# A change to a kernel

A Trainium2 kernel in raw Bass. Each change is traced through the code before it is run; then its result is given, and at the end why.

## The inputs

From the reference program:

~~~python
kernel_name = 'mk_seq_preln_d2_jaxref_r8_7bec94'
~~~

The reference program's inputs, by name, type and shape:

~~~text
L0_attn_hidden_states: float32 [2, 512, 256]
L0_attn_k_cache: float32 [2, 512, 16, 16]
L0_attn_v_cache: float32 [2, 512, 16, 16]
L0_attn_cos: float32 [2, 512, 16]
L0_attn_sin: float32 [2, 512, 16]
L0_attn_Wq: float32 [256, 256]
L0_attn_Wk: float32 [256, 256]
L0_attn_Wv: float32 [256, 256]
L0_attn_Wo: float32 [256, 256]
L0_attn_Wg: float32 [256, 256]
L0_attn_Wb: float32 [256, 16]
L0_attn_conv_wq: float32 [256, 4]
L0_attn_conv_wk: float32 [256, 4]
L0_attn_conv_wv: float32 [256, 4]
L0_attn_norm_w: float32 [16]
L0_ffn_gate_w: float32 [8, 256]
L0_ffn_expert_fc1: float32 [8, 176, 256]
L0_ffn_expert_fc2: float32 [8, 176, 256]
L0_ffn_expert_proj: float32 [8, 256, 176]
L0_ffn_shared_fc1: float32 [704, 256]
L0_ffn_shared_fc2: float32 [704, 256]
L0_ffn_shared_proj: float32 [256, 704]
L0_ffn_shared_gate_w: float32 [1, 256]
L1_attn_Wqkv: float32 [256, 2560]
L1_attn_Wo: float32 [2048, 256]
L1_ffn_gate_w: float32 [16, 256]
L1_ffn_w_gate: float32 [16, 176, 256]
L1_ffn_w_up: float32 [16, 176, 256]
L1_ffn_w_down: float32 [16, 256, 176]
~~~

## The kernel

This version passes the check below. Parts that the changes do not touch are left out, as marked.

~~~python
from contextlib import ExitStack
import numpy as np
import concourse.bass as bass
from concourse import mybir
P = 128
BATCH, SEQ, DIM = 2, 512, 256
TOK = BATCH * SEQ
NT = TOK // P
KD = DIM // P
HALF = TOK // 2
EPS = 1e-5
H0, D0, CONV = 16, 16, 4
CH = 16
NCH = SEQ // CH
HH = P // D0
# ... lines 16 to 44 left out
    def by(self, instruction, k=1):
        self.n += k
        return instruction.then_inc(self.sem, k)
def build(nc, io):
    ctx = ExitStack()
    with ctx:
# ... lines 51 to 58 left out
        ident = sb("ident", [P, P])
# ... lines 60 to 73 left out
        arena = sb("arena", [P, ARENA])
# ... lines 75 to 87 left out
        class Norm:
# ... lines 89 to 114 left out
            def pe_turn(self, pe, half):
                pe.wait_ge(ln_xn, 4 * (half + 1))
                for k in range(KD):
                    q = half * KD + k
                    for j in range(4):
                        mm = nc.tensor.transpose(bank[q][:, j * P:(j + 1) * P],
                                                 xn[:, half * 4 + j, k * P:(k + 1) * P], ident[:])
                    mm.then_inc(ln_tp, 1)
        norm = Norm()
        rest = make_rest(nc, io, sem, sb, arena, bank, dict(
            x_sb=x_sb, xn=xn, xnT=xnT, ident=ident, causal_t=causal_t, stats=stats, mv=mv, std=std, rstd=rstd,
            eps_ln=eps_ln, warm=warm, rw=rw, tri=tri, w0=w0, s_xres=s_xres, s_const=s_const, n_const=n_const,
            ln_st=ln_st, ln_mv=ln_mv, ln_rs=ln_rs, ln_std=ln_std, ln_xn=ln_xn, ln_tp=ln_tp, ln_xT=ln_xT))
        attn0 = make_attn0(nc, io, sem, sb, arena, bank, rest, dict(
            warm=warm, xnT=xnT, xn=xn, ident=ident, headmask=headmask, w0=w0, wo0=wo0, conv_w=conv_w, norm_w=norm_w,
# ... lines 130 to 133 left out
        def _(sp):
            for j in range(2):
                sp.dma_start(x_sb[:, 2 * j:2 * j + 2, :], io["x"][:, 2 * j:2 * j + 2, :]).then_inc(s_x[j].sem, 16)
            sp.dma_start(ident[:], io["ident"]).then_inc(s_id.sem, 16)
# ... lines 138 to 174 left out
def make_rest(nc, io, sem, sb, arena, bank, g):
    warm, spare = g["warm"], iter(range(2, 10))
    x_sb, xn, xnT, ident, causal_t, stats, mv, std, rstd, eps_ln, rw, tri, w0 = (
        g[n] for n in ("x_sb", "xn", "xnT", "ident", "causal_t", "stats", "mv", "std", "rstd", "eps_ln", "rw", "tri", "w0"))
# ... lines 179 to 232 left out
    py = [at(8192 + DIM * i, DIM) for i in range(NY)]
# ... lines 234 to 314 left out
    HT = P // 2
# ... lines 316 to 369 left out
    s_pl, s_pf, s_tab, s_zf, s_rows, s_we = (sem(f"ds_{n}") for n in ("pl", "pf", "tab", "zf", "rows", "we"))
# ... lines 371 to 392 left out
    class Rest:
# ... lines 394 to 417 left out
        def ln_turn(self, pe, e):
            pe.wait_ge(ln_xn, NT + 2 * e + 2)
            for k in range(KD):
                for i, n in enumerate(LN[e]):
                    mm = nc.tensor.transpose(LN_BANK[e][:, (2 * k + i) * P:(2 * k + i + 1) * P],
                                             self.normed(e, n)[:, k * P:(k + 1) * P], ident[:])
# ... lines 424 to 451 left out
        def route_a(self, dve, r):
# ... lines 453 to 457 left out
            nc.vector.tensor_tensor(c.lg[:], ps, c.sm[:, 0, :].unsqueeze(2).to_broadcast([P, 4, E]),
# ... lines 459 to 471 left out
        def route_soft(self, dve, r):
# ... lines 473 to 477 left out
            step(dve, nc.vector.tensor_tensor(c.ex[:], c.ex[:], c.sm[:, 1, :].unsqueeze(2).to_broadcast([P, 4, E]), ALU.mult))
        def both_ways(self, r):
            E, c = MOE[RT[r][0]][0], scr[r]
            return c.ex.unsqueeze(2).to_broadcast([P, 4, E, E]), c.ex.unsqueeze(3).to_broadcast([P, 4, E, E])
# ... lines 482 to 488 left out
        def route_ties(self, dve, r):
# ... lines 490 to 492 left out
            self.step(dve, nc.vector.tensor_tensor(eqf, eqf, tri[s][:].unsqueeze(1).to_broadcast([P, 4, E * E]), ALU.mult))
# ... lines 494 to 517 left out
        def cw_turn(self, pe):
            _, _, bk = RT[3]
            pe.wait_ge(s_cw, 1)
            for l in range(4):
                mm = nc.tensor.transpose(bk[0:E1, l * P:(l + 1) * P], scr[3].cw[:, l, :], ident[:])
# ... lines 523 to 527 left out
        def places1(self, pe, h):
# ... lines 529 to 532 left out
            for l in range(3):
                mm = nc.tensor.matmul(bk[:, E1 * (l + 1):4 * E1].rearrange("p (t e) -> p t e", e=E1), ones[:],
                                      c.mk[:, l:l + 1, :].to_broadcast([P, 3 - l, E1]),
# ... lines 536 to 547 left out
        def rows1_index(self, dve, h):
            c, step = scr[2 + h], self.step
            bc = lambda a, n: a.unsqueeze(1).to_broadcast([P, E1, n])
            dve.wait_ge(s_pl, RD1[h])
            step(dve, nc.vector.tensor_tensor(c.over, c.cnt.unsqueeze(2).to_broadcast([P, E1, 8]), bc(c_edge1[:], 8), ALU.is_gt))
# ... lines 553 to 556 left out
            step(dve, nc.vector.tensor_tensor(c.pos, c.pos,
                                              c.dl.unsqueeze(1).to_broadcast([P, 4, E1]), ALU.add))
            nc.vector.scalar_tensor_tensor(out=xa[h][:, :, DIM:XW], in0=c.lg[:], scalar=float(HALF),
                                           in1=tokid[:].unsqueeze(2).to_broadcast([P, 4, E1]),
# ... lines 561 to 571 left out
        def rows1_edges(self, dve, h):
            c, step = scr[2 + h], self.step
            for o in (0, NP1):
                s_r.by(nc.vector.tensor_tensor(c.ge[:, o:o + NP1, :], c_row1[:, o:o + NP1].unsqueeze(2).to_broadcast([P, NP1, E1]),
                                               c.dl.unsqueeze(1).to_broadcast([P, NP1, E1]), ALU.is_ge))
# ... lines 577 to 582 left out
        def rows1_owner(self, dve, h):
# ... lines 584 to 586 left out
            for u in range(2):
                q = slice(u * HR, (u + 1) * HR)
                s_r.by(nc.vector.tensor_tensor(oh[h][q], ej[q, u, :].unsqueeze(2).to_broadcast([HR, NP1, E1]),
                                               c_exp1[q].unsqueeze(1).to_broadcast([HR, NP1, E1]), ALU.is_equal))
# ... lines 591 to 601 left out
        def pair_turn(self, pe, J):
# ... lines 603 to 605 left out
            for k in range(KD):
                mm = nc.tensor.transpose(p_x[:, k * P:(k + 1) * P], xr[:, J % NX, k * P:(k + 1) * P], ident[:])
# ... lines 608 to 625 left out
        def pair_hidden(self, pe, J):
# ... lines 627 to 631 left out
            for q in range(2):
                mm = nc.tensor.transpose(p_h[0:HB, q * P:(q + 1) * P], ph[:, J % 2, q * HB:(q + 1) * HB], ident[:])
# ... lines 634 to 727 left out
        def places(self, pe, r):
# ... lines 729 to 737 left out
            for l in range(3):
                mm = nc.tensor.matmul(bk[:, o + E * (l + 1):o + 32].rearrange("p (t e) -> p t e", e=E), ones[:],
                                      dp.mk[:, r, l:l + 1, :].to_broadcast([P, 3 - l, E]),
                                      start=False, stop=(r == 0 and l == 2), skip_group_check=True)
            if r == 1:
                mm = nc.tensor.matmul(bk[:, o:o + 32].rearrange("p (t e) -> p t e", e=E), ones[:],
                                      dp.mks[:, 0:1, :].to_broadcast([P, 4, E]), start=False, stop=True, skip_group_check=True)
# ... lines 745 to 748 left out
        def place_read(self, dve, r):
            dve.wait_ge(s_pf, r + 1)
            ps = bank[7][:, 32 * r:32 * r + 32].rearrange("p (t e) -> p t e", e=8)
            nc.vector.tensor_tensor(dp.pos[:, r, :, :], ps, c_base[:].unsqueeze(1).to_broadcast([P, 4, 8]),
# ... lines 753 to 769 left out
        def block_table(self, dve):
            E, step = MOE[0][0], self.step
            bc = lambda a: a.unsqueeze(1).to_broadcast([P, E, E])
            step(dve, nc.vector.tensor_tensor(dp.over, bank[7][:, 64:64 + E].unsqueeze(2).to_broadcast([P, E, E]), bc(c_edge[:]),
# ... lines 774 to 778 left out
            row = c_row[:].unsqueeze(2).to_broadcast([P, NB, E])
            step(dve, nc.vector.tensor_tensor(dp.ge, row, dp.ce.unsqueeze(1).to_broadcast([P, NB, E]), ALU.is_ge))
            step(dve, nc.vector.tensor_reduce(dp.ej, dp.ge, AX.X, ALU.add))
            step(dve, nc.vector.tensor_tensor(dp.ge, dp.ge, dp.nb.unsqueeze(1).to_broadcast([P, NB, E]), ALU.mult))
# ... lines 783 to 788 left out
        def place_back(self, dve):
# ... lines 790 to 793 left out
            step(dve, nc.vector.tensor_tensor(v(dp.gp), v(dp.pos), dp.dl.unsqueeze(1).to_broadcast([P, 8, E]), ALU.add))
# ... lines 795 to 802 left out
        def block_turn(self, pe, j):
# ... lines 804 to 808 left out
            for k in range(KD):
                mm = nc.tensor.transpose(b_x[:, k * P:(k + 1) * P], xg[:, j % 3, k * P:(k + 1) * P], ident[:])
# ... lines 811 to 825 left out
        def block_hidden(self, pe, j):
# ... lines 827 to 831 left out
            for q in range(2):
                mm = nc.tensor.transpose(b_h[0:HB, q * P:(q + 1) * P], bh[:, j % 2, q * HB:(q + 1) * HB], ident[:])
# ... lines 834 to 912 left out
        def load_cb(self, sp, M):
# ... lines 914 to 917 left out
            for a, b, e in pieces[M]:
                src = cw_dram[e:e + 1, c0:c0 + n].to_broadcast([b - a, n])
# ... lines 920 to 943 left out
        def sp(self, sp, attn0):
# ... lines 945 to 949 left out
            zeros = attn0.zeros.unsqueeze(1).to_broadcast([P, 13, DIM])
# ... lines 951 to 988 left out
            for n in range(NH):
# ... lines 990 to 1003 left out
                if 2 <= n < 10:
                    q = n - 2
                    sp.dma_start(rows1[0].rearrange("(a p) d -> p a d", p=P)[:, 4 * q:4 * q + 4, :],
                                 zr.unsqueeze(1).to_broadcast([P, 4, XW])).then_inc(s_zf, 16)
# ... lines 1008 to 1034 left out
        def pool(self, pool):
# ... lines 1036 to 1071 left out
            for n in range(NH):
                pool.wait_ge(s_ex, n + 1)
                for o, gap in ((0, 512), (P_OFF[3], P)):
                    blocks = pr[:, o:o + 2 * gap].rearrange("p (a n) -> p a n", a=2)[:, :, 0:P]
                    nc.gpsimd.tensor_tensor(blocks, blocks, causal_t[:].unsqueeze(1).to_broadcast([P, 2, P]),
# ... lines 1077 to 1130 left out
        def down(self, pe, M, attn0):
# ... lines 1132 to 1142 left out
            rows = slice(0, HT if thin(M) else P)
            for j in range(n // P):
                l = c0 // P + j
                mm = nc.tensor.matmul(Y[s][half][l // 2][:, (l % 2) * DIM:(l % 2 + 1) * DIM],
                                      (hh, hh1)[s][rows, M % 3, j * P:(j + 1) * P], (w_dn, w_dn1)[s][rows, slot_of(M), :],
# ... lines 1148 to 1184 left out
        def turn(self, pe, n):
            for pair in range(2):
                pe.wait_ge(s_on, n * 2 + 1 + pair)
                for t in range(2):
                    o = (pair * 2 + t) * P
                    mm = nc.tensor.transpose(b_o[pair][:, t * P:(t + 1) * P], on[:, o:o + P], ident[:])
# ... lines 1191 to 1511 left out
        def dve(self, dve, attn0):
# ... lines 1513 to 1573 left out
            for n in range(NH):
# ... lines 1575 to 1600 left out
                for pair in range(2):
# ... lines 1602 to 1605 left out
                    nc.vector.tensor_tensor(on[:, pair * 2 * P:(pair + 1) * 2 * P].rearrange("p (t d) -> p t d", t=2),
                                            o[:, :, 0:DH],
                                            rc[:, 2 * pair:2 * pair + 2].unsqueeze(2).to_broadcast([P, 2, DH]),
# ... lines 1609 to 1694 left out
def make_attn0(nc, io, sem, sb, arena, bank, rest, g):
    xnT, xn, ident, headmask, w0, wo0, conv_w, norm_w = (
        g[n] for n in ("xnT", "xn", "ident", "headmask", "w0", "wo0", "conv_w", "norm_w"))
# ... lines 1698 to 1707 left out
    XO = 10240 + 2 * XYW
    comp = at(XO, 4096).rearrange("p (g j u) -> p g j u", g=2, j=CH)
    qk = at(XO + 4096, 4096).rearrange("p (a t y) -> p a t y", a=KD, y=2)
    qn_, kc = qk[:, :, :, 0], qk[:, :, :, 1]
    vc = at(6144, 2048).rearrange("p (a t) -> p a t", a=KD)
    ftc = at(XO + 4096, 4096).rearrange("p (u y r) -> p u y r", u=P, y=2)
    NP = KD * BATCH * (SEQ + CONV - 1)
    sq = [at(XO + 8192 + NP * t, 2048).rearrange("p (a t) -> p a t", a=KD) for t in range(2)]
# ... lines 1716 to 1728 left out
    hdiag = sb("hdiag", [P, 4, D0])
    seed = w0f[:, 1024:1280]
# ... lines 1731 to 1746 left out
    hmc = lambda h: headmask[:, h * D0:h * D0 + 1]
    hm8 = headmask[:].rearrange("p (h x) -> p h x", x=D0)[:, :, 0]
# ... lines 1749 to 1754 left out
    s_siq = sem("a0_siq")
    s_siv = sem("a0_siv")
    s_sqk = sem("a0_sqk")
    s_sqq = sem("a0_sqq")
# ... lines 1759 to 1785 left out
    s_ft = sem("a0_ft")
    s_fta = sem("a0_fta")
# ... lines 1788 to 1855 left out
    class Attn0:
# ... lines 1857 to 1859 left out
        def sp(self, sp):
            sp.wait_ge(s_qz, 1)
            sp.wait_ge(s_qc, 1)
            for q in range(4):
                for j in range(4):
                    o = q % 2 * 64 + j * D0
                    sp.dma_start(qx[32 * j:32 * j + D0, q, :], qc[o:o + D0, q // 2, :]).then_inc(s_qx, 16)
        def pe(self, pe):
# ... lines 1868 to 1884 left out
            def betas(half):
                for n in range(4 * half, 4 * half + 4):
                    for k in range(KD):
                        mm = nc.tensor.matmul(bank[0][:, n * H0:(n + 1) * H0], xnT[:, k, n * P:(n + 1) * P],
                                              w0[:, B_, k, ::D0], start=(k == 0), stop=(k == KD - 1),
# ... lines 1890 to 1899 left out
            def grams(a, t):
# ... lines 1901 to 1903 left out
                pe.wait_ge(s_siq, a + 1)
# ... lines 1905 to 1916 left out
            def turn_k(i):
                for j in range(4):
                    m = 4 * i + j
                    n, a = m // 2, m % 2
                    mm = nc.tensor.transpose(bank[1 + i % 2][:, j * P:(j + 1) * P], kc[:, a, n * P:(n + 1) * P], ident[:])
# ... lines 1922 to 1937 left out
            sums(sq[0], s_sqk, bank[3], s_ssk, (0,))
# ... lines 1939 to 1941 left out
            sums(sq[0], s_sqk, bank[3], s_ssk, (1,))
# ... lines 1943 to 1948 left out
            nc.tensor.transpose(bank[3][:, 0:P], wn[:], ident[:]).then_inc(s_wt, 1)
            def turn_u(i):
# ... lines 1951 to 1955 left out
                for j in range(4):
                    mm = nc.tensor.transpose(bank[4 + i % 4][:, j * P:(j + 1) * P], comp[:, g2, j0 + j, :], ident[:])
# ... lines 1958 to 1968 left out
            for i in range(4):
                for j in range(4):
                    m = 4 * i + j
                    n, a = m // 2, m % 2
                    mm = nc.tensor.transpose(bank[i][:, j * P:(j + 1) * P], vc[:, a, n * P:(n + 1) * P], ident[:])
# ... lines 1974 to 2001 left out
            def turn_ft(i):
# ... lines 2003 to 2006 left out
                for r in range(4):
                    mm = nc.tensor.transpose((bank[6] if i == 7 and r >= 2 else b_ft[i % 3])[:, r * P:(r + 1) * P],
                                             ful[y][:, r0 + r, :, :].rearrange("p c j -> p (c j)"), ident[:])
                mm.then_inc(s_ft, 1)
            turn_ft(0)
            sums(sq[1], s_sqq, bank[6], s_ssq)
# ... lines 2013 to 2049 left out
            for h in range(2):
                nc.tensor.matmul(sacc[h][:, 0:256], ident[:], seed, start=True, stop=False, skip_group_check=True)
# ... lines 2052 to 2101 left out
        def fin_turn(self, pe, t):
# ... lines 2103 to 2107 left out
            for j in range(4):
                mm = nc.tensor.transpose(b_fin[:, j * P:(j + 1) * P], fsq[:, j * P:(j + 1) * P], ident[:])
# ... lines 2110 to 2115 left out
                for k in range(KD):
                    mm = nc.tensor.matmul(b_fin[:, b * DIM:(b + 1) * DIM], fyt[:, (b * 2 + k) * P:(b * 2 + k + 1) * P],
                                          wo0[:, k, :], start=(k == 0), stop=(k == KD - 1), skip_group_check=True)
            if 1 in batches:
                mm.then_inc(s_fo, 1)
        def act(self, act):
            act.wait_ge(s_cst.sem, g["n_cst"])
            def pads(q):
                t, a, b = PROJ[q]
                act.wait_ge(s_pp, q + 1)
                nc.scalar.activation((kpre, qpre, vc)[t][:, a, b * SEQ:(b + 1) * SEQ], proj_bank(q)[:], ACT.Copy,
                                     scale=conv_w[:, t, a, CONV - 1:CONV]).then_inc(s_pe, 1)
            def kb(e):
                a, t = e // 4, e % 4
                if e % 4 == 0:
                    act.wait_ge(s_sik, a + 1)
                if e >= 3:
                    act.wait_ge(s_gr, 2 * (e - 3) + 2)
                for h in KBA:
                    ins = nc.scalar.activation(
                        kbd[e % 3][:, :, :, h, :],
                        kc[:, a, :].rearrange("p (b t c j) -> p b t c j", b=BATCH, t=4, c=8)[:, :, t, :, :],
                        ACT.Copy, scale=hmc(h))
                ins.then_inc(s_kba, 1)
            def silu_k(a):
                act.wait_ge(s_cv, (9, 18)[a])
                nc.scalar.activation(kc[:, a, :], kpre[:, a, :], ACT.Silu).then_inc(s_sik, 1)
            def silu_q(a):
                act.wait_ge(s_cv, (12, 24)[a])
                nc.scalar.activation(qn_[:, a, :], qpre[:, a, :], ACT.Silu).then_inc(s_siq, 1)
            def silu_v(a):
                act.wait_ge(s_cvv, 6 * (a + 1))
                nc.scalar.activation(vc[:, a, :], vc[:, a, :], ACT.Silu).then_inc(s_siv, 1)
            nc.scalar.activation(warm[:, 1:2], warm[:, 0:1], ACT.Silu)
            pads(0)
            pads(1)
            g["norm"].act_turn(act, 1)
            for q in range(2, 5):
                pads(q)
            silu_k(0)
            pads(5)
            kb(0)
            silu_q(0)
            pads(6)
            kb(1)
            pads(7)
            pads(8)
            silu_k(1)
            kb(2)
            silu_q(1)
            kb(3)
            pads(9)
            kb(4)
            pads(10)
            kb(5)
            act.wait_ge(s_b, 2)
            nc.scalar.activation(beta[:], bank[0][:, 0:P], ACT.Sigmoid).then_inc(s_bs, 1)
            pads(11)
            kb(6)
            kb(7)
            silu_v(0)
            act.wait_ge(s_wt, 1)
            nc.scalar.copy(wul[:], bank[3][:, 0:P]).then_inc(s_wul, 1)
            silu_v(1)
            for i in range(8):
                j0, g2 = i // 2 * 4, i % 2
                act.wait_ge(s_ua, i + 1)
                nc.scalar.copy(pul[:, j0:j0 + 4, 4 * g2:4 * g2 + 4, :].rearrange("p j c i -> p j (c i)"),
                               bank[4 + i % 4][:].rearrange("p (j x y) -> p j x y", j=4, y=2)[:, :, :, 0]).then_inc(s_uz, 1)
                if g2:
                    act.wait_ge(s_uz, 3 * (i // 2) + 2)
                    if i == 1:
                        act.wait_ge(s_pz, 3)
                    for j in range(j0, j0 + 4):
                        ins = nc.scalar.copy(ful[1][:, j:CH, :, j].rearrange("p r c -> p c r"), pul[:, j, :, j:CH])
                    ins.then_inc(s_uz, 1)
            for i in range(4):
                act.wait_ge(s_vt, i + 1)
                nc.scalar.copy(rt[:, 2 * i:2 * i + 2, :, D0:32].rearrange("p n h d -> p (n h) d"),
                               bank[i][:].rearrange("p (m d) -> p m d", d=D0)).then_inc(s_siv, 1)
# ... lines 2196 to 2204 stand in the diff
                act.wait_ge(s_g, i + 1)
                nc.scalar.activation(gate[:, 2 * i:2 * i + 2, :].rearrange("p n c -> p (n c)"), bank[i % 2][:],
                                     ACT.Sigmoid).then_inc(s_ge, 1)
            def ft_out(i):
                y, r0, n = i % 2, i // 2 * 4, 2 if i == 7 else 4
                act.wait_ge(s_ft, i + 1)
                nc.scalar.copy(ftc[:, :, y, r0:r0 + n].rearrange("p u r -> p r u"),
                               b_ft[i % 3][:, 0:n * P].rearrange("p (r u) -> p r u", r=n)).then_inc(s_fta, 1)
            for a in range(KD):
                for u in range(2):
                    ins = nc.scalar.copy(qc[:, a, :].rearrange("p (n v u x) -> p n v u x", n=NT, v=2, u=2)[:, :, :, u, :],
                                         qn_[:, a, :].rearrange("p (n u v x) -> p n u v x", n=NT, v=2, u=2)[:, :, u, :, :])
            ins.then_inc(s_qc, 1)
            act.wait_ge(s_qc, 1)
            for i in range(3):
                ft_out(i)
            gates(0)
            gates(1)
            ft_out(3)
            gates(2)
            ft_out(4)
            gates(3)
            for i in range(5, 8):
                ft_out(i)
            def spread(i):
                t, b, hh = fi_of(i)
                u0 = (b * 4 + t) * 16 + hh * 8
                if i == 0:
                    act.wait_ge(s_fta, 8)
                    act.wait_ge(s_el, el_n + 3)
                    act.wait_ge(s_cvv, 12)
                    act.wait_ge(s_ssq, 1)
                if i >= 3:
                    act.wait_ge(s_xy, i - 2)
                src = ftc[:, u0:u0 + 8, :, :].rearrange("p u y r -> p (u y) r")
                for c in spread_of(i)[1]:
                    ins = nc.scalar.activation(ftbd[i % 3].rearrange("p h y c r -> p (h y) c r")[:, :, place_c(c), :], src,
                                               ACT.Copy, scale=hmc(c))
                ins.then_inc(s_sda, 1)
            def xye(i):
                act.wait_ge(s_xy, i + 1)
                if i == 0:
                    act.wait_ge(s_sz, 1)
                if i >= 8:
                    act.wait_ge(s_uo[0], 8 * (i // 4 - 1))
                    act.wait_ge(s_uo[1], 8 * (i // 4 - 1))
                nc.scalar.copy(xy_x(i), xy_from(i, 0)).then_inc(s_xya, 1)
            for i in range(4):
                spread(i)
            for i in range(4):
                xye(i)
            spread(4)
            act.wait_ge(s_one, 1)
            for c in range(NCH):
                t, c8, par, u, s = c // 8, c % 8, c % 2, c // 4, c // 2 % 2
                if c < NCH - 1:
                    for h in range(2):
                        act.wait_ge(s_uo[h], c + 1)
                        if c == 0:
                            act.wait_ge(s_sz, 2)
                        if c >= 1:
                            act.wait_ge(s_su[h], c)
                        rows = slice(s * 32, s * 32 + 32)
                        src = uo[h][s][rows, 0:256].rearrange("p (j b n) -> p j b n", j=2, b=2)[:, :, 0, :]
                        dst = ub[s][rows, 2 * h:2 * h + 2, 0:64]
                        if par:
                            ins = nc.scalar.activation(dst, src, ACT.Copy, scale=evod[rows, 1:2])
                        else:
                            ins = nc.scalar.copy(dst, src)
                        ins.then_inc(s_uba[h], 1)
                if c == NCH - 1:
                    rest.exps(act, 0)
                if par:
                    for h in range(2):
                        act.wait_ge(s_uo[h], c + 1)
                        if c8 == 1 and t >= 2:
                            act.wait_ge(s_fy, 2 * (t - 2) + 1)
                        for b in range(BATCH):
                            o = b * 64 + (1 - s) * 32
                            pr = c8 // 2
                            ins = nc.scalar.copy(
                                fin[t % 2].rearrange("p (b q n) -> p b q n", b=2, q=4)[pr * 32:pr * 32 + 32, b, 2 * h:2 * h + 2, :],
                                uo[h][s][o:o + 32, 0:256].rearrange("p (j b n) -> p j b n", j=2, b=2)[:, :, b, :])
                        ins.then_inc(s_oe[h], 1)
                if par == 0 and c < 24:
                    xye(4 + c // 2)
                if par == 0 and 5 + c // 2 < NFI:
                    spread(5 + c // 2)
                if t and c8 == 2:
                    self.act_std(act, t - 1)
                if t and c8 == 5:
                    self.act_turn(act, t - 1)
                if c in (20, 25):
                    rest.ln_std(act, (c - 20) // 5)
                if c in (24, 27):
                    if c == 24:
                        act.wait_ge(s_g, 4)
                    rest.ln_evac(act, (c - 24) // 3)
        def act_std(self, act, t):
            act.wait_ge(s_fss, 2 * t + 2)
            nc.scalar.activation(fst[1], fst[0], ACT.Sqrt).then_inc(s_fsd, 1)
        def act_turn(self, act, t):
            act.wait_ge(s_ftt, t + 1)
            nc.scalar.copy(fyt, b_fin[:]).then_inc(s_fte, 1)
        def pool(self, pool):
            pool.memset(place[:], 0.0).then_inc(s_pz, 1)
            pool.wait_ge(g["ln_xn"], 8)
            pool.memset(xyf, 0.0).then_inc(s_sz, 1)
            pool.wait_ge(s_pz, 1)
            pool.wait_ge(s_cst.sem, g["n_cst"])
            pool.wait_ge(g["s_id"].sem, 16)
            nc.gpsimd.tensor_copy(place[:, :, 0:D0], ident[:].rearrange("p (h d) -> p h d", d=D0)).then_inc(s_one, 1)
            for e in range(8):
                a, t = e // 4, e % 4
                pool.wait_ge(s_sik, a + 1)
                if e >= 3:
                    pool.wait_ge(s_gr, 2 * (e - 3) + 2)
                for h in KBP:
                    ins = nc.gpsimd.tensor_scalar(
                        kbd[e % 3][:, :, :, h, :],
                        kc[:, a, :].rearrange("p (b t c j) -> p b t c j", b=BATCH, t=4, c=8)[:, :, t, :, :],
                        hmc(h), 1.0, ALU.mult, ALU.mult)
                ins.then_inc(s_kbp, 1)
                if e in (3, 5):
                    a = (e - 3) // 2
                    pool.wait_ge(s_sik, a + 1)
                    nc.gpsimd.tensor_tensor(sq[0][:, a, :], kc[:, a, :], kc[:, a, :], ALU.mult).then_inc(s_sqk, 1)
            pool.wait_ge(s_gr, 12)
            pool.memset(ful[0], 0.0).then_inc(s_pz, 1)
            pool.wait_ge(s_gr, 14)
            pool.memset(ful[1], 0.0).then_inc(s_pz, 1)
            pool.wait_ge(s_pz, 3)
            for r in range(CH):
                ins = pool.memset(ful[0][:, r, :, r:r + 1], 1.0)
            ins.then_inc(s_pz, 1)
            pool.wait_ge(s_const.sem, n_const)
            for k in range(KD):
                nc.gpsimd.tensor_scalar(wo0[:, k, :], wo0[:, k, :], norm_w[:, 0:1], 1.0, ALU.mult, ALU.mult).then_inc(s_one, 1)
            pool.wait_ge(s_ut, 8)
            pool.memset(at(XO, 4096), 0.0).then_inc(s_qz, 1)
            nc.gpsimd.memset(hdiag[:], 0.0).then_inc(s_pz, 1)
            nc.gpsimd.memset(seed, 0.0).then_inc(s_pz, 1)
            pool.wait_ge(s_pz, 6)
# ... lines 2348 to 2358 stand in the diff
            pool.wait_ge(s_srk, 2)
            pool.wait_ge(s_b, 2)
            pool.wait_ge(s_g, 4)
            pool.memset(ubf, 0.0).then_inc(s_sz, 1)
            pool.memset(place[:], 0.0).then_inc(s_sz, 1)
            def spread(i):
                t, b, hh = fi_of(i)
                u0 = (b * 4 + t) * 16 + hh * 8
                if i == 0:
                    pool.wait_ge(s_fta, 8)
                    pool.wait_ge(s_el, el_n + 3)
                    pool.wait_ge(s_cvv, 12)
                    pool.wait_ge(s_ssq, 1)
                if i >= 3:
                    pool.wait_ge(s_xy, i - 2)
                src = ftc[:, u0:u0 + 8, :, :].rearrange("p u y r -> p (u y) r")
                for c in spread_of(i)[2]:
                    ins = nc.gpsimd.tensor_scalar(ftbd[i % 3].rearrange("p h y c r -> p (h y) c r")[:, :, place_c(c), :], src,
                                                  hmc(c), 1.0, ALU.mult, ALU.mult)
                ins.then_inc(s_sdp, 1)
            def finish_sq(t):
                o = fin[t % 2]
                pool.wait_ge(s_oe[0], 4 * t + 4)
                pool.wait_ge(s_oe[1], 4 * t + 4)
                if t:
                    pool.wait_ge(s_ftt, t)
                nc.gpsimd.tensor_tensor(fsq, o, o, ALU.mult).then_inc(s_fsq, 1)
            def finish_y(t):
                o = fin[t % 2]
                pool.wait_ge(s_fri, t + 1)
                ov = o.rearrange("p (n d) -> p n d", d=D0)
                nc.gpsimd.tensor_tensor(fsq.rearrange("p (n d) -> p n d", d=D0), ov,
                                        fst[2].unsqueeze(2).to_broadcast([P, 32, D0]), ALU.mult).then_inc(s_fy, 1)
                pool.wait_ge(s_fy, 2 * t + 1)
                v = fsq.rearrange("p (b c) -> p b c", b=2)
                nc.gpsimd.tensor_tensor(v, v, gate[:].rearrange("p (b t) c -> p b t c", b=2)[:, :, t, :],
                                        ALU.mult).then_inc(s_fy, 1)
            def scale_v(t):
                pool.wait_ge(s_siv, KD + 4)
                for b in range(BATCH):
                    n = b * 4 + t
                    ins = nc.gpsimd.tensor_tensor(rt[:, n, :, D0:32], rt[:, n, :, D0:32],
                                                  wz[:, n * H0:(n + 1) * H0].unsqueeze(2).to_broadcast([P, H0, D0]), ALU.mult)
                ins.then_inc(s_rv, 1)
            for i in range(NFI):
                spread(i)
                if i in (3, 5, 7):
                    scale_v((i - 1) // 2)
                if i in (10, 14):
                    finish_sq((i - 10) // 4)
                if i in (12, 15):
                    finish_y((i - 12) // 3)
            for t in range(2, 4):
                finish_sq(t)
                finish_y(t)
        def dve(self, dve):
            def taps(q):
                t, a, b = PROJ[q]
                sig, base = (s_cv, 3 * q) if q < 8 else (s_cvv, 3 * (q - 8))
                dst = (kpre, qpre, vc)[t][:, a, b * SEQ:(b + 1) * SEQ]
                dve.wait_ge(s_pe, q + 1)
                for tap in range(CONV - 1):
                    back = CONV - 1 - tap
                    if tap:
                        dve.wait_ge(sig, base + tap)
                    nc.vector.scalar_tensor_tensor(out=dst[:, back:], in0=proj_bank(q)[:, 0:SEQ - back],
                                                   scalar=conv_w[:, t, a, tap:tap + 1], in1=dst[:, back:],
                                                   op0=ALU.mult, op1=ALU.add).then_inc(sig, 1)
            dve.wait_ge(s_cst.sem, g["n_cst"])
            par = headmask[:].rearrange("p (q s x) -> p s q x", s=2, x=D0)[:, :, :, 0]
            nc.vector.tensor_reduce(evod[:], par, AX.X, ALU.add).then_inc(s_w, 1)
            def cmp_(gi):
                a, t, b = gi // 8, gi // 2 % 4, gi % 2
                u0 = (b * 4 + t) * H0 + a * 8
                dve.wait_ge(s_gr, gi + 1)
                nc.vector.tensor_copy(comp[:, :, :, u0:u0 + 8].rearrange("p g j h -> p g h j"),
                                      bank[4 + gi % 4][:, 0:256].rearrange("p (g h j) -> p g h j", g=2, h=8)).then_inc(s_cmp, 1)
            def cmps(e):
                cmp_(2 * e)
                cmp_(2 * e + 1)
            def rke(i):
                dve.wait_ge(s_kt, i + 1)
                n0 = 2 * i
                nc.vector.tensor_tensor(rt[:, n0:n0 + 2, :, 0:D0].rearrange("p n h d -> p (n h) d"),
                                        bank[1 + i % 2][:].rearrange("p (m d) -> p m d", d=D0),
                                        wz[:, n0 * H0:(n0 + 2) * H0].unsqueeze(2).to_broadcast([P, 32, D0]),
# ... lines 2445 to 2469 left out
            dve.wait_ge(s_siq, 2)
# ... lines 2471 to 2475 left out
            def scale_a(i):
# ... lines 2477 to 2480 left out
                nc.vector.tensor_tensor(
                    aul[:, j0:j0 + 4, 4 * g2:4 * g2 + 4, :].rearrange("p j c i -> p j (c i)"),
                    bank[4 + i % 4][:].rearrange("p (j x y) -> p j x y", j=4, y=2)[:, :, :, 1],
                    wul[:, 64 * g2:64 * g2 + 64].unsqueeze(1).to_broadcast([P, 4, 64]),
                    ALU.mult).then_inc(s_ua, 1)
            dve.wait_ge(s_pz, 4)
            for m in range(CH + 2):
# ... lines 2488 to 2494 left out
                if i < CH - 1:
# ... lines 2496 to 2499 left out
                    nc.vector.tensor_tensor(tt, aul[:, i, :, i + 1:CH].rearrange("p c r -> p r c").unsqueeze(3).to_broadcast([P, n, 8, w]),
                                            ful[0][:, i, :, 0:w].unsqueeze(1).to_broadcast([P, n, 8, w]),
                                            ALU.mult).then_inc(s_el, 1)
                if z >= 1:
# ... lines 2504 to 2507 left out
                    nc.vector.tensor_tensor(tz, pul[:, z, :, z:CH].rearrange("p c r -> p r c").unsqueeze(3).to_broadcast([P, nz, 8, z]),
                                            ful[0][:, z, :, 0:z].unsqueeze(1).to_broadcast([P, nz, 8, z]),
# ... lines 2510 to 2520 left out
            for n in (0, 4):
                nc.vector.tensor_tensor(rt[:, n, :, D0:32], rt[:, n, :, D0:32],
                                        wz[:, n * H0:(n + 1) * H0].unsqueeze(2).to_broadcast([P, H0, D0]), ALU.mult).then_inc(s_el, 1)
# ... lines 2524 to 2560 left out
            for h in range(2):
                nc.vector.tensor_copy(sh[:, 2 * h:2 * h + 2, :].rearrange("p q n -> p (q n)"), seed).then_inc(s_sh[h], 1)
            spread(4)
            for c in range(NCH):
                t, c8, par, u, s = c // 8, c % 8, c % 2, c // 4, c // 2 % 2
                if c < NCH - 1:
                    for h in range(2):
# ... lines 2568 to 2572 left out
                        rows = slice(64 + s * 32, 64 + s * 32 + 32)
                        src = uo[h][s][rows, 0:256].rearrange("p (j b n) -> p j b n", j=2, b=2)[:, :, 1, :]
                        dst = ub[s][rows, 2 * h:2 * h + 2, 64:P]
                        if par:
                            ins = nc.vector.tensor_scalar(dst, src, evod[rows, 1:2], None, ALU.mult)
# ... lines 2578 to 2580 left out
                    for h in range(2):
                        dve.wait_ge(s_su[h], c + 1)
                        dst = sh[:, 2 * h:2 * h + 2, :].rearrange("p q (b n) -> p (q b) n", b=2)
                        nc.vector.tensor_tensor(dst, sacc[h][:, 0:256].rearrange("p (x n) -> p x n", x=4),
                                                hdiag[:].rearrange("p h d -> p (h d)").unsqueeze(1).to_broadcast([P, 4, 64]),
# ... lines 2586 to 2604 left out
        def fin_ss(self, dve, t):
            dve.wait_ge(s_fsq, t + 1)
            nc.vector.tensor_reduce(fst[2], fsq.rearrange("p (n d) -> p n d", d=D0), AX.X, ALU.add).then_inc(s_fss, 1)
            dve.wait_ge(s_fss, 2 * t + 1)
            nc.vector.scalar_tensor_tensor(out=fst[0].rearrange("p (b h) -> p b h", b=2),
                                           in0=fst[2].rearrange("p (b h) -> p b h", b=2), scalar=1.0 / D0,
# ... lines 2611 to 2620 left out
def layouts(inp):
# ... lines 2622 to 2639 left out
        E, K, F, S = MOE[s]
# ... lines 2641 to 2651 left out
    out["ident"] = np.eye(P, dtype=np.float32)
    out["identb"] = np.eye(P).astype(mybir.dt.np(BF16))
    same = p[:, None] // D0 == p[None, :] // D0
# ... lines 2655 to 2669 left out
    if "attn0" in STAGES:
        ws = [f("L0_attn_Wk"), f("L0_attn_Wq"), f("L0_attn_Wv"), np.repeat(f("L0_attn_Wb"), D0, axis=1),
# ... lines 2672 to 2690 left out
~~~

## The check

Each version is built for the chip and then run in the instruction-level simulator with its race detector on. The run must end, and the outputs must be finite and agree with the reference within bounds. A version can fail by a data race, a semaphore race, a deadlock, NaN or inf, wrong values, a read of memory that it has not written, or a refusal by the build. The simulator fills memory that was never written with NaN and refuses most reads of bytes that still belong to an earlier tile.

## Change 1, to the kernel above

~~~diff
--- before.py
+++ after.py
@@ -2196,9 +2196,6 @@
             for u in range(8):
                 act.wait_ge(s_kqm, u + 1)
                 nc.scalar.copy(kq[:, u, :], bank[6 + u % 2][:]).then_inc(s_kqe, 1)
-                if u in (2, 5):
-                    act.wait_ge(s_siq, 2)
-                    nc.scalar.activation(sq[1][:, u // 3, :], qn_[:, u // 3, :], ACT.Square).then_inc(s_sqq, 1)
             act.wait_ge(s_w, 3)
             nc.scalar.activation(kn[:], rkn[:], ACT.Sqrt).then_inc(s_srk, 1)
             def gates(i):
@@ -2348,11 +2345,13 @@
             for h in range(4):
                 rows = slice(32 * h, 32 * h + 32)
                 nc.gpsimd.memset(hdiag[rows, h, :], 1.0)
-                for x in range(4):
-                    ins = nc.gpsimd.tensor_copy(seed[rows, x * 64 + h * D0:x * 64 + (h + 1) * D0],
-                                                ident[rows, 32 * h + D0:32 * h + 32])
+                ins = nc.gpsimd.tensor_copy(seed[rows].rearrange("p (x h d) -> p x h d", x=4, d=D0)[:, :, h, :],
+                                            ident[rows, 32 * h + D0:32 * h + 32].unsqueeze(1).to_broadcast([32, 4, D0]))
             ins.then_inc(s_seed, 1)
             pool.wait_ge(s_seed, 1)
+            pool.wait_ge(s_siq, 2)
+            for a in range(KD):
+                nc.gpsimd.tensor_tensor(sq[1][:, a, :], qn_[:, a, :], qn_[:, a, :], ALU.mult).then_inc(s_sqq, 1)
             pool.wait_ge(s_rk, 4)
             pool.wait_ge(s_srk, 1)
             nc.gpsimd.tensor_tensor(wz[:], kn[:], beta[:], ALU.mult).then_inc(s_srk, 1)
~~~

### Trace

1. Hunks in diff order.
   - ACT: the two `Square` activations at u = 2 and 5, their `s_siq` wait and their two `s_sqq` increments go.
   - Pool: four `tensor_copy` calls per h into `seed` become one strided copy with a broadcast `ident` input.
   - Pool: after `s_seed`, a wait `s_siq >= 2`, then two multiplies qn_*qn_ into `sq[1]`, each incrementing `s_sqq`.

2. Seed copy. `seed = w0f[:, 1024:1280]` has 256 columns; "p (x h d)" with x=4, d=16 gives h=4. `[:, :, h, :]` is [32, 4, 16] with columns x*64 + h*16 + 0..15. For h=0 these are 0–15, 64–79, 128–143 and 192–207; for h=3 they are 48–63 up to 240–255. These are the old columns. The input is [32, 16], unsqueezed and broadcast to [32, 4, 16], again `ident[rows, 32h+16:32h+32]`. Both sides start at partition 32h, and partitions are carried in dim 0. `ident` landed before (`s_id` 16), and `pool.wait_ge(s_pz, 6)` covers the zeroing of `seed`. `ins` is now the copy of h=3, and `s_seed` still receives one increment; the earlier copies touch other partitions on the same queue. Equivalent.

3. Operands of the multiply. `sq[1][:, a, :]` is [128, 1024] in SBUF, and `qn_[:, a, :]` is the same shape with step 2. Pool computes `sq[0]` from `kc` in this form. No PSUM operand appears, and both inputs are one tensor. Mathematically this is Square. Legal.

4. Who wrote `qn_`? `silu_q(a)` increments `s_siq` once each, total 2, so waiting for 2 covers both halves. ACT issues both before `kb(4)`, with no dependence on this late Pool position, so the wait adds no cycle.

5. Count of `s_sqq`: ACT gave two, Pool gives two, in order on one queue. PE's `sums(sq[1], s_sqq, bank[6], s_ssq)` sees the same total. Its inner waits are left out, but either 1 then 2 or 2 is reachable.

6. Can Pool's lateness hang PE? PE reaches `sums(sq[1])` after `turn_ft(0)`. Pool reaches the squares after `s_ut` 8, its `s_pz` increments and `s_seed`; none needs `s_ssq` as printed. The squares stand before `wait_ge(s_rk, 4)`, so they do not wait for that count. PE's `turn_u` stands earlier than `turn_ft(0)`. No cycle shows.

7. WAR on `qn_`: `qk` and `ftc` are both at(XO + 4096, 4096). `ft_out(0)` on ACT writes `ftc[:, :, 0, 0:4]`, spread over the whole region, including `qn_`. The reader was ACT itself; now it is Pool. Does anything order Pool's read before `ft_out(0)`? ACT's own waits are `s_kqm`, `s_w`, `s_qc` and `s_ft >= 1`; none names `s_sqq` or `s_ssq`. `turn_ft(0)` is issued ahead of `sums(sq[1])`, so that call does not protect it.

8. An indirect route exists. `kc` is in the same bytes, and `turn_k(i)` reads it for i = 0..3. For the passing `ft_out(0)` to be safe with only these waits, those reads must precede `turn_ft(0)` on PE. `turn_k` uses `bank[1 + i % 2]`, so `turn_k(2)` reuses bank 1 after `rke(0)` has read it. `rke` multiplies by `wz`, which Pool writes after the new squares. The chain is squares, `wz`, `rke(0)`, `turn_k(2)`, `turn_ft(0)`, `ft_out(0)`. Each Q7 core works its own 16 partitions in order, and completion of `wz` needs all eight, so it also implies the squares are done. The `turn_k` calls and their waits are left out; the layout forces this reading.

9. Writes to `sq[1]`: at(XO + 10252, 2048). NP = 2*2*515 = 2060, and no earlier use of these bytes is printed. Taps on `qpre` finish before `silu_q`. The Pool memset at(XO, 4096) does not reach it. Later occupants such as `ftbd` wait on `s_ssq` 1 in the `spread` functions of ACT and Pool. Another scratch between these two uses is not printed.

10. Removed ACT wait `s_siq` 2: ACT later reads `qn_` itself for `qc`. Between lie many ACT instructions, and the explicit waits on `s_kqm` 8 depend on PE work; PE waits for `s_siq` in `grams` ("pe.wait_ge(s_siq, a + 1)"). `s_kqm`, if it follows the grams on PE, thus carries the order.

11. Neighbours: the squares and the following `wz` use different buffers. The cost is only Pool time before `wz`.

12. Forecast: no fault follows from the printed lines. The riskiest access is Pool's read of `qn_` under the coming `ftc` write, closed by `wz` following it on Pool and `turn_k(2)` needing `rke(0)`. If that chain is absent, a data race would come first. A pass is expected.

Verdict before the run: it passes the check (chance of passing: 75 in 100).

### Result

The version failed with a data race.

~~~text
RaceCondition: Single-core race (core 0)
WRITE(arena) without proper synchronization with prior op READ(arena) which is Pool instruction #68, but this WRITE is only synchronized with Pool instructions through #54.
Prior Instruction I-1022 :  PL TensorTensor wait:S[a0_siq]>=2 out=[dt.float32@arena_set+28940:[[39300, 128], [1, 1024]]] in=[dt.float32@arena_set+22784:[[39300, 128], [2, 1024]], dt.float32@arena_set+22784:[[39300, 128], [2, 1024]]] op=AluOpType.mult  update:S[a0_sqq]++1
Current Instruction I-1750 : ACT TensorCopy wait:S[a0_ft]>=1 out=[dt.float32@arena_set+22784:[[39300, 128], [1, 4], [32, 128]]] in=[dt.float32@bank4_set:[[512, 128], [1, 512]]]  update:S[a0_fta]++1
~~~

## Trying a fix

The message pairs Pool #68, a read of `arena` from offset 22784 with step 2, with ACT's write from 22784 after `a0_ft >= 1`. The read is the a = 0 square, since its output is `sq[1]` at 28940 = 22784 + 6156; the write is `ft_out(0)`. `qn_` and `ftc` share at(XO + 4096, 4096). ACT is ordered only behind Pool #54, so the `wz` route assumed in step 8 does not order this pair. Moving the squares from ACT to Pool took them out of what `act.wait_ge(s_qc, 1)` covers, since its increment is on ACT's own copy. ACT must see both `s_sqq` increments before its first `ftc` write. A wait ahead of the first `ft_out` covers both halves and all later `ft_out` calls, and leaves the `qc` copies, which only read `qn_`, free.

~~~diff
--- before.py
+++ after.py
@@ -2214,4 +2214,5 @@
             ins.then_inc(s_qc, 1)
             act.wait_ge(s_qc, 1)
+            act.wait_ge(s_sqq, 2)
             for i in range(3):
                 ft_out(i)
~~~

Both Pool multiplies increment `s_sqq` on completion, so count 2 orders both reads before every ACT write of `ftc`. Before them Pool waits for `s_ut`, its own `s_pz` and `s_seed`, and `s_siq`, which ACT raised much earlier; no printed wait there needs `ft_out`, so no cycle is expected. The remaining risk is a left-out use of the `sq[1]` bytes, or a left-out writer of `ftc` on another engine. Chance of passing: 87 in 100.

The patched version passed the check.

The run confirms that both increments of `s_sqq` order the squares before ACT's `ftc` writes and that the wait closes no cycle; the patched version was not run on a chip. The patch cures the fault and keeps the squares on Pool. The overlap that it takes away of the squares with the `ft_out` calls was the fault itself. The forecast left the other uses of `sq[1]` and `ftc` as a risk in left-out lines, and the run reported no fault there.

## Why change 1 failed

Before the change, both `Square` activations preceded the `qc` copies on ACT, and `act.wait_ge(s_qc, 1)`, which waits for the last of those copies, stood before `ft_out(0)`. Across engines only a semaphore orders a read before the write that reuses its bytes. On a chip the hazard is real, since the Trainium skill's overview says engines run independently: Pool could square transposed `ftc` values instead of q. Whether the timing would show it is not run.

The trace in hindsight. Step 7 found the exact pair and rightly saw that neither `s_ft` nor `sums(sq[1])` orders it. Step 8 then dismissed it with an assumed chain, "squares, `wz`, `rke(0)`, `turn_k(2)`", taking the Pool product as the `wz` that `rke` reads.

The printed lines argue against that. Pool does `pool.wait_ge(s_rk, 4)` before writing `wz`, which likely counts the four `rke` calls, so `rke` would read the earlier contents and come first. ACT's printed waits from the `s_kqm` loop, where the squares had stood, to `ft_out(0)` are on `s_kqm`, `s_w`, `s_qc` and `s_ft`. None is incremented by Pool after the squares in printed code.

"The layout forces this reading" was inference: the safety of `kc` needs PE's reads done, and says nothing about when Pool finishes. Step 11's claim that the cost is only Pool time falls with step 8, since the move also lost the cover of ACT's own `s_qc` wait. Step 12 named the race as the outcome if the chain were absent, then forecast a pass.

To carry over. When a read moves to another engine, list what overwrites its source bytes next and show that the writer is ordered after the new reader, by a direct wait or by a chain whose every link is checked. Before using a buffer's value as a link in a chain, check which of its writes the consumer actually reads.
